# A change to a kernel

A Trainium2 kernel in Tile. Each change is traced through the code before it is run; then its result is given, and at the end why.

## The reference

~~~python
import numpy as np
import jax
import jax.numpy as jnp
def _softmax(x, axis=-1):
    return jax.nn.softmax(x, axis=axis)
def _gelu(x):
    return jax.nn.gelu(x, approximate=True)
def _silu(x):
    return jax.nn.silu(x)
def _sigmoid(x):
    return jax.nn.sigmoid(x)
def _layernorm(x, axis=-1, eps=1e-5):
    m = jnp.mean(x, axis=axis, keepdims=True)
    v = jnp.var(x, axis=axis, keepdims=True)
    return (x - m) / jnp.sqrt(v + eps)
def _scatter_add(tgt, idx, src, axis=0):
    return tgt.at[idx].add(src)
def _segment_sum(src, seg, n):
    return jax.ops.segment_sum(src, seg, n)
kernel_name = 'mk_conv_preact_d2_conv_nchw8_5b6c1f'
def setup_inputs(seed: int = 0):
    np.random.seed(seed)
    _w = jnp.asarray
    def _rec_inputs():
        import jax
        import jax.numpy as jnp
        _gk = jax.random.key(seed)
        x = 0.4999 + 0.2886 * jax.random.normal(jax.random.fold_in(_gk, 1), (32, 8, 256, 256), jnp.float32)
        return x
    x = _rec_inputs()
    def _L0_conv_setup():
        import jax, jax.numpy as jnp
        import numpy as np
        B, C_IN, C_OUT, HID, H, W = (32, 8, 8, 128, 256, 256)
        R, EPS, BETA, STEPS = (3.9, 0.3, 0.15, 15)
        GATE_HID = 8
        def _conv(x, w, b=None, groups=1):
            kh, kw = (w.shape[-2], w.shape[-1])
            y = jax.lax.conv_general_dilated(x, w, window_strides=(1, 1), padding=[(kh // 2, kh // 2), (kw // 2, kw // 2)], dimension_numbers=('NCHW', 'OIHW', 'NCHW'), feature_group_count=groups)
            if b is not None:
                y = y + b[None, :, None, None]
            return y
        key = jax.random.key(seed)
        ks = jax.random.split(key, 10)
        x = jax.random.uniform(ks[0], (B, C_IN, H, W), dtype=jnp.float32)
        K_raw = jnp.abs(jax.random.uniform(ks[1], (C_OUT, 1, 3, 3), dtype=jnp.float32))
        K_local = K_raw / K_raw.sum(axis=(-1, -2), keepdims=True)
        s = 0.05
        Wp = jax.random.normal(ks[2], (HID, C_IN, 3, 3), dtype=jnp.float32) * s
        bp = jax.random.normal(ks[3], (HID,), dtype=jnp.float32) * s
        Wu = jax.random.normal(ks[4], (C_OUT, HID, 1, 1), dtype=jnp.float32) * s
        bu = jax.random.normal(ks[5], (C_OUT,), dtype=jnp.float32) * s
        gate_in = C_IN + 2 * C_OUT
        Wg1 = jax.random.normal(ks[6], (GATE_HID, gate_in, 3, 3), dtype=jnp.float32) * s
        bg1 = jax.random.normal(ks[7], (GATE_HID,), dtype=jnp.float32) * s
        Wg2 = jax.random.normal(ks[8], (C_OUT, GATE_HID, 1, 1), dtype=jnp.float32) * s
        bg2 = jax.random.normal(ks[9], (C_OUT,), dtype=jnp.float32) * s
        return dict(x=x, K_local=K_local, Wp=Wp, bp=bp, Wu=Wu, bu=bu, Wg1=Wg1, bg1=bg1, Wg2=Wg2, bg2=bg2)
    _L0_conv_all = _L0_conv_setup()
    _L0_conv_in = {k: v for k, v in _L0_conv_all.items() if k in ('K_local', 'Wp', 'bp', 'Wu', 'bu', 'Wg1', 'bg1', 'Wg2', 'bg2', )}
    del _L0_conv_all
    def _L1_conv_setup():
        import jax
        import jax.numpy as jnp
        from jax import lax
        import numpy as np
        MAX_Q = 127.0
        def _quantize(v, scale):
            return jnp.clip(jnp.round(v * scale), -MAX_Q, MAX_Q)
        key = jax.random.key(seed)
        kx, kw, kb = jax.random.split(key, 3)
        x = jax.random.normal(kx, (32, 8, 384, 384), dtype=jnp.float32)
        weight = jax.random.normal(kw, (8, 8, 3, 3), dtype=jnp.float32) * 0.1
        bias = jax.random.normal(kb, (8,), dtype=jnp.float32) * 0.01
        return {'x': x, 'weight': weight, 'bias': bias}
    _L1_conv_all = _L1_conv_setup()
    _L1_conv_in = {k: v for k, v in _L1_conv_all.items() if k in ('weight', 'bias', )}
    del _L1_conv_all
    return {
        "x": x,
        "L0_conv_K_local": _L0_conv_in["K_local"],
        "L0_conv_Wp": _L0_conv_in["Wp"],
        "L0_conv_bp": _L0_conv_in["bp"],
        "L0_conv_Wu": _L0_conv_in["Wu"],
        "L0_conv_bu": _L0_conv_in["bu"],
        "L0_conv_Wg1": _L0_conv_in["Wg1"],
        "L0_conv_bg1": _L0_conv_in["bg1"],
        "L0_conv_Wg2": _L0_conv_in["Wg2"],
        "L0_conv_bg2": _L0_conv_in["bg2"],
        "L1_conv_weight": _L1_conv_in["weight"],
        "L1_conv_bias": _L1_conv_in["bias"],
    }
def reference(x, L0_conv_K_local, L0_conv_Wp, L0_conv_bp, L0_conv_Wu, L0_conv_bu, L0_conv_Wg1, L0_conv_bg1, L0_conv_Wg2, L0_conv_bg2, L1_conv_weight, L1_conv_bias):
    import jax
    import jax.numpy as jnp
    def _L0_conv_ref(x, K_local, Wp, bp, Wu, bu, Wg1, bg1, Wg2, bg2):
        import jax, jax.numpy as jnp
        import numpy as np
        B, C_IN, C_OUT, HID, H, W = (32, 8, 8, 128, 256, 256)
        R, EPS, BETA, STEPS = (3.9, 0.3, 0.15, 15)
        GATE_HID = 8
        def _conv(x, w, b=None, groups=1):
            kh, kw = (w.shape[-2], w.shape[-1])
            y = jax.lax.conv_general_dilated(x, w, window_strides=(1, 1), padding=[(kh // 2, kh // 2), (kw // 2, kw // 2)], dimension_numbers=('NCHW', 'OIHW', 'NCHW'), feature_group_count=groups)
            if b is not None:
                y = y + b[None, :, None, None]
            return y
        drive = x[:, :C_OUT]
        grid = drive
        for _ in range(STEPS):
            mapped = R * grid * (1.0 - grid)
            local = _conv(mapped, K_local, groups=C_OUT)
            physics = (1.0 - EPS) * mapped + EPS * local
            grid = (1.0 - BETA) * physics + BETA * drive
        cml_out = jnp.clip(grid, 0.0001, 1.0 - 0.0001)
        h = jax.nn.relu(_conv(x, Wp, bp))
        nca_out = jax.nn.sigmoid(_conv(h, Wu, bu))
        gin = jnp.concatenate([x, cml_out, nca_out], axis=1)
        g = jax.nn.sigmoid(_conv(jax.nn.relu(_conv(gin, Wg1, bg1)), Wg2, bg2))
        return g * cml_out + (1.0 - g) * nca_out
    def _L1_conv_ref(x, weight, bias):
        import jax
        import jax.numpy as jnp
        from jax import lax
        import numpy as np
        MAX_Q = 127.0
        def _quantize(v, scale):
            return jnp.clip(jnp.round(v * scale), -MAX_Q, MAX_Q)
        sx = MAX_Q / jnp.max(jnp.abs(x))
        sw = MAX_Q / jnp.max(jnp.abs(weight))
        qx = _quantize(x, sx)
        qw = _quantize(weight, sw)
        out_i32 = lax.conv_general_dilated(qx, qw, window_strides=(1, 1), padding=[(1, 1), (1, 1)], lhs_dilation=(1, 1), rhs_dilation=(1, 1), dimension_numbers=('NCHW', 'OIHW', 'NCHW'))
        out = out_i32 / (sx * sw)
        return out + bias[None, :, None, None]
    def _gn(v, G=4, eps=1e-5):
        B_, C_, H_, W_ = v.shape
        g = v.reshape(B_, G, C_ // G, H_, W_)
        m = jnp.mean(g, axis=(2, 3, 4), keepdims=True)
        s = jnp.var(g, axis=(2, 3, 4), keepdims=True)
        return ((g - m) / jnp.sqrt(s + eps)).reshape(v.shape)
    def _ln_c(v, eps=1e-6):
        m = jnp.mean(v, axis=1, keepdims=True)
        s = jnp.var(v, axis=1, keepdims=True)
        return (v - m) / jnp.sqrt(s + eps)
    def _ln_t(v, eps=1e-5):
        m = jnp.mean(v, axis=-1, keepdims=True)
        s = jnp.var(v, axis=-1, keepdims=True)
        return (v - m) / jnp.sqrt(s + eps)
    def _to_tokens(v):
        B_, C_, H_, W_ = v.shape
        return v.reshape(B_, C_, H_ * W_).transpose(0, 2, 1)
    def _from_tokens(t, like):
        B_, C_, H_, W_ = like.shape
        return t.transpose(0, 2, 1).reshape(B_, C_, H_, W_)
    x = x + _L0_conv_ref(_gn(x), L0_conv_K_local, L0_conv_Wp, L0_conv_bp, L0_conv_Wu, L0_conv_bu, L0_conv_Wg1, L0_conv_bg1, L0_conv_Wg2, L0_conv_bg2)
    x = x + _L1_conv_ref(_gn(x), L1_conv_weight, L1_conv_bias)
    return x
~~~

## The kernel

This version passes the check below. Parts that the changes do not touch are left out, as marked.

~~~python
from contextlib import ExitStack
import numpy as np
import concourse.bass as bass
import concourse.tile as tile
from concourse import mybir
from concourse._compat import with_exitstack
F32 = mybir.dt.float32
BF16 = mybir.dt.bfloat16
F32R = mybir.dt.float32r
AF = mybir.ActivationFunctionType
ALU = mybir.AluOpType
AX = mybir.AxisListType
DRAM = bass.MemoryType.DRAM
PSUM = bass.MemoryType.PSUM
P = 128
C = 8
H = W = 256
HID = 128
R_CML, EPS_CML, BETA, STEPS = 3.9, 0.3, 0.15, 15
GN_EPS = 1e-5
MAX_Q = 127.0
ROUND = 1.5 * 2.0**23
NB = 19
STEP = 14
PW = W + 2
PROWS = 268
ROW = 2 * C * PW
PART = PROWS * C * W
R4 = 32
NT = 9
TSTEP = 28
NJ = W // 4
# ... lines 33 to 57 stand in the diff
    for g in range(4):
        k[:, K_GRP + g] = c // 2 == g
    return k
def _patches(kl):
    q, r = np.arange(P) // R4, 2 * (np.arange(P) % 16) + np.arange(P) // 16 % 2
    dq, ky = q[:, None] - q[None, :], r[:, None] - r[None, :] + 1
    upper = (q >= 2)[:, None] & np.ones((P, P), bool)
    kxs = [dq + 2, dq, np.where(upper, dq - 2, dq + 4)]
    out, centre = np.zeros((P, kl.shape[0], 3, P), np.float32), np.zeros((P, 3, P), np.float32)
    for i, kx in enumerate(kxs):
        ok = (kx >= 0) & (kx <= 2) & (ky >= 0) & (ky <= 2)
        for c in range(kl.shape[0]):
            out[:, c, i, :] = np.where(ok, kl[c][ky.clip(0, 2), kx.clip(0, 2)], 0.0)
# ... lines 71 to 73 left out
def kernel_body(
# ... lines 75 to 82 left out
    wg1: bass.AP,
# ... lines 84 to 87 left out
    out: bass.AP,
):
    nc = tc.nc
    B = x.shape[0]
    V, S, G, T = nc.vector, nc.scalar, nc.gpsimd, nc.tensor
    def dram_ap(t, offset, dims):
# ... lines 94 to 101 stand in the diff
    junk = cp.tile([P, 2], F32, name="junk")
# ... lines 103 to 109 stand in the diff
    wp_lo = cp.tile([P, 3, HID], F32R, name="wp_lo")
    wu_z = cp.tile([HID, 56], F32, name="wu_z")
    bp_sb = cp.tile([P, 1], F32, name="bp_sb")
    bv = cp.tile([P, 4], F32, name="bv")
    sw = cp.tile([P, 1], F32, name="sw")
    mean_y = cp.tile([P, B], F32, name="mean_y")
    rstd_y = cp.tile([P, B], F32, name="rstd_y")
    dev_y = cp.tile([P, B], F32, name="dev_y")
    zt = cp.tile([P, 64], F32, name="zt")
    xp_s = [dp.tile([PROWS, 2, C, PW], F32, name=f"xp_s{i}") for i in range(NBUF)]
    gs_s = [dp.tile([3, PROWS, C, W], F32, name=f"gs_s{i}") for i in range(NBUF)]
    y_s = [dp.tile([PROWS, C, W], F32, name=f"y_s{b}") for b in range(B)]
    with tc.tile_pool(name="prep", bufs=1) as pp, tc.tile_pool(name="prep2", bufs=2) as pp2:
        kt = pp.tile([P, K_COLS], F32, name="kt")
        nc.sync.dma_start(kt, konst)
# ... lines 125 to 127 left out
        nc.sync.dma_start(gw, wg1)
# ... lines 129 to 133 left out
        nc.sync.dma_start(wp32, wp)
        V.tensor_copy(wp_hi, wp32)
        V.tensor_tensor(wp_lo, wp32, wp_hi.bitcast(F32), ALU.subtract)
        G.memset(wu_z, 0.0)
        nc.sync.dma_start(wu_z[:, 24:32], wu)
        nc.sync.dma_start(bp_sb, bp)
# ... lines 140 to 164 stand in the diff
        V.tensor_scalar(kc, kc, lin * (1.0 - EPS_CML), None, ALU.mult)
        for c in range(C):
            V.scalar_tensor_tensor(lw[:, c], lw[:, c], lin * EPS_CML, kc, ALU.mult, ALU.add)
        def blocks(dst, src, off):
            for dy in range(3):
                t = kt[:, K_M + dy * P : K_M + (dy + 1) * P].rearrange("p (r o) -> p r o", o=C)
                w = src[:, off(dy) : off(dy) + C].unsqueeze(1).to_broadcast([P, 16, C])
                if dy == 0:
                    V.tensor_tensor(dst.rearrange("p (r o) -> p r o", o=C), t, w, ALU.mult)
                else:
                    tmp = pp2.tile([P, P], F32, name="tmp", tag="tmp")
                    V.tensor_tensor(tmp.rearrange("p (r o) -> p r o", o=C), t, w, ALU.mult)
                    V.tensor_tensor(dst, dst, tmp, ALU.add)
        V.tensor_tensor(
            gw2.rearrange("p (r o) -> p r o", o=C),
            kt[:, K_M + P : K_M + 2 * P].rearrange("p (r o) -> p r o", o=C),
            g2.unsqueeze(1).to_broadcast([P, 16, C]),
            ALU.mult,
        )
        wmax = pp.tile([P, 1], F32, name="wmax")
        V.tensor_reduce(wmax, wl, AX.X, ALU.max, apply_absolute_value=True)
        wall = pp.tile([P, 1], F32, name="wall")
        G.partition_all_reduce(wall, wmax, P, bass.bass_isa.ReduceOp.max)
        V.reciprocal(sw, wall)
        V.tensor_scalar(sw, sw, MAX_Q, None, ALU.mult)
        V.tensor_scalar(wl, wl, sw, None, ALU.mult)
        V.tensor_scalar(wl, wl, ROUND, ROUND, ALU.add, ALU.subtract)
        V.tensor_scalar(wl, wl, MAX_Q, -MAX_Q, ALU.min, ALU.max)
        for dx in range(3):
            t32 = pp2.tile([P, P], F32, name="t32", tag="t32")
            blocks(t32, wl, lambda dy: (dy * 3 + dx) * C)
            V.tensor_copy(qw[:, dx, :], t32)
    with ExitStack() as one:
        one.enter_context(tc.manual_schedule(engines={mybir.EngineType.PE}))
# ... lines 199 to 215 stand in the diff
        d_a = [fixed([P, TU, NJ], f"d_a{i}") for i in range(4)]
        d_b = [fixed([P, TU, NJ + 1], f"d_b{i}") for i in range(4)]
        for t in m_a:
            G.memset(t[:, :, 0], 0.0)
            G.memset(t[:, :, NJ + 1], 0.0)
        for t in d_b:
            G.memset(t[:, :, 0], 0.0)
            G.memset(t[:, :, NJ], 0.0)
        def normalise(jobs):
            def begin(b, gs):
                xrs = []
                for g in gs:
                    xr = xp.tile([P, 2, 2, W], F32, name="xr", tag="xr")
                    nc.sync.dma_start(
                        xr.rearrange("p c h w -> p (c h) w"),
                        dram_ap(x, (b * C + 2 * g) * H * W, [[W, P], [P * W, 4], [1, W]]),
                    )
                    xrs.append(xr)
                return b, gs, xrs
            def take(b, gs, xrs):
                mv = st.tile([P, 2, 2], F32, name="mv", tag="mv")
                stats = st.tile([P, 2, 2, 6], F32, name="stats", tag="stats")
                for i, xr in enumerate(xrs):
                    for j in range(2):
                        V.bn_stats(stats[:, i, j, :], xr[:, j].rearrange("p h w -> p (h w)"))
                    V.bn_aggr(mv[:, i, :], stats[:, i].rearrange("p j s -> p (j s)"))
                return b, gs, xrs, mv
            def scale(b, gs, xrs, mv):
                n = len(gs)
                m = mean_x[:, b, gs[0] : gs[0] + n]
                pm = ps_c.tile([P, 512], F32, name="pm", tag="pt")
                T.matmul(pm[:, 0:n], avg, mv[:, :n, 0], start=True, stop=True)
                V.tensor_copy(m, pm[:, 0:n])
# ... lines 249 to 274 left out
            def end(b, gs, xrs, e):
# ... lines 276 to 278 left out
                rstd = rstd_x[:, b, gs[0] : gs[0] + n]
                V.tensor_scalar(rstd, pv[:, 0:n], GN_EPS, None, ALU.add)
                G.tensor_tensor(rstd, rstd, mhalf[:, 0:n], ALU.pow)
                for g, xr in zip(gs, xrs):
                    flat = xr.rearrange("p c h w -> p (c h w)")
# ... lines 284 to 299 left out
            ahead = None
            for job in [*jobs, None]:
# ... lines 302 to 307 left out
                ahead = take(*now) if job else None
                yield 0.5
        NG = B // GB
        ready = set()
        def lattice(g):
            def load(u):
                c, out, dmas = u % C, [], []
                assert all((u // C * GB + i, c // 2) in ready for i in range(GB))
                for s in range(2):
                    i = (2 * u + s) % 4
                    da, db = d_a[i], d_b[i]
                    for k in range(2):
                        src = gs_s[((u // C) * GB + 2 * s + k) % NBUF]
# ... lines 321 to 342 left out
            def store(b, c, fmt, t, k):
                dmas = []
                for q in range(4):
                    o = 1 if fmt == "b" and q == 0 else 0
                    phase = (q if fmt == "a" else (q + 3) % 4) * NJ
                    for odd in range(2):
                        part = R4 * q + 16 * odd
# ... lines 350 to 386 left out
            for c in range(C):
                u = g * C + c
                ds = units[u]
                for step in range(STEPS):
# ... lines 391 to 395 left out
                    for i, ts in enumerate(tiles):
# ... lines 397 to 402 left out
                        for part in range(3):
                            for s, a2b, n, pt in jobs:
# ... lines 405 to 409 left out
                                T.matmul(
                                    pt[half], lw[:, c, k, half], beside if part == 2 else own,
                                    start=part < 2, stop=part > 0,
                                )
                        for s, a2b, n, pt in jobs:
                            gt = gp.tile([P, 6 * (NJ + 1)], F32, name="gt", tag="gt")
                            gt = gt[:, : 6 * n].rearrange("p (t j) -> p t j", j=n)
                            d = ds[s][1 if a2b else 0]
                            V.scalar_tensor_tensor(gt, pt, FLOOR, d[:, ts, :], ALU.max, ALU.add)
                            if step == STEPS - 1:
                                V.tensor_scalar(d[:, ts, :], gt, 0.0001, 1.0 - 0.0001, ALU.max, ALU.min)
                                continue
                            to = m_b[s][:, ts, :] if a2b else m_a[s][:, ts, 1 : 1 + NJ]
                            V.scalar_tensor_tensor(to, gt, 1.0, gt, ALU.subtract, ALU.mult)
                            if a2b:
                                edge = m_b[s][:, ts, 0 : NJ + 1 : NJ]
                                G.tensor_tensor(
                                    edge, edge, junk.unsqueeze(1).to_broadcast([P, 6, 2]), ALU.mult
                                )
                        for s, a2b, n, pt in jobs:
                            for k in range(2):
                                if i != k + 1:
                                    continue
                                if step == STEPS - 1:
                                    b = g * GB + 2 * s + k
                                    later.extend(store(b, c, "b" if a2b else "a", ds[s][1 if a2b else 0], k))
                                elif not a2b:
                                    exchange(m_a[s], k)
                        if step == STEPS - 1 and u + 1 in units:
                            begin(units[u + 1], ts)
                        background(3)
                    yield 5.91
# ... lines 442 to 484 stand in the diff
                                stop=(dx == 2 and w is wp_lo),
                            )
# ... lines 487 to 509 stand in the diff
                        acc.rearrange("p (k j q) -> p k q j", k=2, q=4),
                        AF.Sigmoid, bias=bv[:, 2:3],
                    )
# ... lines 513 to 568 stand in the diff
            for i, t in enumerate((mean_x, rstd_x)):
                V.tensor_tensor(pick, t[:, b, :], grp, ALU.mult)
                V.tensor_reduce(sc[:, i : i + 1], pick, AX.X, ALU.add)
# ... lines 572 to 603 stand in the diff
        PARTS = (
            (1, slice(0, 256), slice(0, 256)),
            (0, slice(64, 256), slice(0, 192)),
            (0, slice(1, 64), slice(192, 255)),
            (2, slice(0, 192), slice(64, 256)),
# ... lines 609 to 720 stand in the diff
                yield from gen
        def together(main, t_main, filler, t_filler):
            done_m = done_f = 0.0
            for w in main:
                done_m += w
                while filler and done_f * t_main < done_m * t_filler:
# ... lines 727 to 730 left out
            if filler:
                for _ in filler:
                    pass
        def both(a, t_a, b, t_b):
            done_a = done_b = 0.0
            while a or b:
# ... lines 737 to 741 left out
                    done_a += w
                else:
                    w = next(b, None)
                    if w is None:
                        b = None
# ... lines 747 to 753 stand in the diff
                yield from f(b)
        units, later, issued, stored, sums = {}, [], [0], {}, []
        def after(g, gen):
            while issued[0] < stored[g]:
                yield 4.0
            yield from gen
        T_NCA, T_GATE, T_PREP, T_LATTICE = 520.0, 158.0, 34.0, 8 * 45 * 1.97
        for _ in prep(0, ((0,),)):
            pass
        for g in range(NG):
            fill, t = images(nca, g), T_NCA
            if g:
                fill, t = both(fill, t, after(g - 1, images(gate, g - 1)), T_GATE), t + T_GATE
# ... lines 767 to 773 stand in the diff
        for _ in images(gate, NG - 1):
            pass
        while sums:
            sums.pop(0)()
    with ExitStack() as two:
        two.enter_context(tc.manual_schedule())
        pool = lambda name, bufs, **kw: two.enter_context(
            tc.tile_pool(name=name, bufs=bufs, reuse_waits="tile", **kw)
# ... lines 782 to 784 left out
        def load(b):
            y = yp.tile([P, NB, W], F32, name="yb", tag="yb")
            (nc.sync if b < 4 else nc.scalar).dma_start(
                y, dram_ap(y_s[b], 0, [[W, P], [STEP * C * W, NB], [1, W]])
# ... lines 789 to 792 left out
        V.tensor_reduce(gmax, dev_y, AX.X, ALU.max)
        gall = sp.tile([P, 1], F32, name="gall")
        G.partition_all_reduce(gall, gmax, P, bass.bass_isa.ReduceOp.max)
        sx = sp.tile([P, 1], F32, name="sx")
        V.reciprocal(sx, gall)
        V.tensor_scalar(sx, sx, MAX_Q, None, ALU.mult)
        inv = sp.tile([P, 1], F32, name="inv")
        V.tensor_tensor(inv, sx, sw, ALU.mult)
        V.reciprocal(inv, inv)
        qs = sp.tile([P, B], F32, name="qs")
# ... lines 803 to 809 stand in the diff
            G.memset(t[:, :, PW - 1], 0.0)
        HALVES = ((0, 10), (10, NB))
        def scaled(b, y, h):
            h0, h1 = HALVES[h]
            t = tp.tile([P, 10, W], F32, name="tq", tag="tq")[:, : h1 - h0, :]
            V.tensor_scalar(
                t, y[:, h0:h1, :], mean_y[:, b : b + 1], qs[:, b : b + 1], ALU.subtract, ALU.mult
            )
            V.tensor_scalar(t, t, ROUND, ROUND - MAX_Q, ALU.add, ALU.max)
            return t
        def quantised(b, t, h):
            for k0, k1 in ((0, 10),) if h == 0 else ((0, 8), (8, 9)):
                V.tensor_scalar(
                    qt[b % 2][h][:, k0:k1, 1 : 1 + W], t[:, k0:k1, :], ROUND + MAX_Q, ROUND,
                    ALU.min, ALU.subtract,
                )
        def convolved(b, h):
            h0, h1 = HALVES[h]
            o = op.tile([P, 10, W], F32, name="ob", tag="ob")
            for k0 in range(0, h1 - h0, 2):
# ... lines 830 to 832 left out
                runs = [(0, n, qw)]
                if h0 + k0 == 0:
                    runs = [(0, 1, qwm[:, 0]), (1, n, qw)]
                elif h0 + k0 == NB - 1:
                    runs = [(0, 1, qwm[:, 1])]
                for i, j, w in runs:
                    for dx in range(3):
                        T.matmul(
                            pt[:, i:j, :], w[:, dx, :],
# ... lines 842 to 846 left out
        def store(queue, b, o, h, ks):
            for k in ks:
                rows = STEP if k < NB - 1 else 4
                queue.dma_start(
                    dram_ap(out, b * C * H * W + STEP * k * W, [[W, rows], [H * W, C], [1, W]]),
                    o[C : C + rows * C, k - HALVES[h][0], :],
                )
        last = None
        for b in range(B + 1):
# ... lines 856 to 860 left out
            if last:
                i, os_ = last
                yi = ys.pop(i)
                for h, (h0, h1) in enumerate(HALVES):
                    o = os_[h][:, : h1 - h0, :]
                    V.tensor_tensor(o, o, yi[:, h0:h1, :], ALU.add)
                store(nc.sync, i, os_[0], 0, range(0, 10))
                store(nc.sync, i, os_[1], 1, range(10, 13))
            done = last
            if b < B:
                last = b, [convolved(b, h) for h in range(2)]
            if done:
                i, os_ = done
# ... lines 874 to 878 left out
    L0_conv_Wg2, L0_conv_bg2, L1_conv_weight, L1_conv_bias,
):
    import concourse.bacc as bacc
    from concourse.bass_utils import run_bass_kernel_spmd
    a = np.asarray
# ... lines 884 to 894 stand in the diff
    for q in (0, 64):
        wp[q : q + 48] = np.stack([w24, w24], axis=1).reshape(48, 3, HID)
    bvec = np.stack([a(L0_conv_bg1), a(L0_conv_bg2), a(L0_conv_bu), a(L1_conv_bias)], axis=1)
    ins = {
        "x": a(x),
# ... lines 900 to 903 left out
        "wu": a(L0_conv_Wu).reshape(C, HID).T,
        "wg1": wg1,
        "wg2": rep(a(L0_conv_Wg2).reshape(C, C).T),
        "w1": rep(w1),
        "bp": a(L0_conv_bp).reshape(HID, 1),
        "bvec": rep(bvec),
    }
    ins = {k: np.ascontiguousarray(v) for k, v in ins.items()}
    nc = bacc.Bacc("TRN2", target_bir_lowering=False, num_devices=1)
    aps = [
        nc.dram_tensor(f"in_{k}_dram", v.shape, mybir.dt.from_np(v.dtype), kind="ExternalInput").ap()
        for k, v in ins.items()
    ]
    aps.append(nc.dram_tensor("out_0_dram", a(x).shape, F32, kind="ExternalOutput").ap())
# ... lines 918 to 921 left out
~~~

## The check

Each version is built for the chip and then run in the instruction-level simulator with its race detector on. The run must end, and the outputs must be finite and agree with the reference within bounds. A version can fail by a data race, a semaphore race, a deadlock, NaN or inf, wrong values, a read of memory that it has not written, or a refusal by the build. The simulator fills memory that was never written with NaN and refuses most reads of bytes that still belong to an earlier tile. Tile gives a tile its slot at its first write; tiles of one tag take their slots in the order in which the code first writes them, while other ready work may be reordered; a deadlock over slots is found when the kernel is built.

## Change 1, to the kernel above

~~~diff
--- before.py
+++ after.py
@@ -33,25 +33,18 @@
 GB = 4
 NBUF = 3 * GB
 FLOOR = -1.0e12
-K_M, K_SEL, K_MASK, K_JUNK, K_GRP = 0, 384, 768, 773, 775
-K_COLS = 779
-NG8 = 11
-NBH = 32
+K_M, K_SEL, K_MASK, K_JUNK, K_GRP = 0, 384, 512, 514, 516
+K_COLS = 520
+NT8 = 8
 def _constants():
     r, c = np.arange(P) // C, np.arange(P) % C
     k = np.zeros((P, K_COLS), np.float32)
     for dy in range(3):
         k[:, K_M + dy * P : K_M + (dy + 1) * P] = r[:, None] - r[None, :] == dy - 1
-    n = 2 * H * W
     same = (c[:, None] // 2) == (c[None, :] // 2)
-    i, ro = np.arange(P) // 32, np.arange(P) % 32 // C
-    full = ro < 3
-    valid = (full, full & (i < 3), full & ((i < 2) | ((i == 2) & (ro == 0))))
-    for j, (mask, cols) in enumerate(zip(valid, (20.0 * W, 1.0 * W, 1.0 * W))):
-        k[:, K_SEL + j * P : K_SEL + (j + 1) * P] = same * mask[:, None] * (cols / n)
-        k[:, K_MASK + j] = mask
-    k[:, K_MASK + 3] = r >= 1
-    k[:, K_MASK + 4] = r <= 4
+    k[:, K_SEL : K_SEL + P] = same / 32.0
+    k[:, K_MASK + 0] = r >= 1
+    k[:, K_MASK + 1] = r <= 4
     q = np.arange(P) // R4
     k[:, K_JUNK + 0] = q >= 1
     k[:, K_JUNK + 1] = q == 0
@@ -94,8 +87,8 @@
         return bass.AP(t.tensor, t.offset + offset, dims)
     cp = ctx.enter_context(tc.tile_pool(name="const", bufs=1))
     dp = ctx.enter_context(tc.tile_pool(name="scratch", bufs=1, space=DRAM))
-    masks = cp.tile([P, 5], F32, name="masks")
-    sel = cp.tile([P, 3, P], F32, name="sel")
+    masks = cp.tile([P, 2], F32, name="masks")
+    sel = cp.tile([P, P], F32, name="sel")
     avg = cp.tile([P, P], F32, name="avg")
     mhalf = cp.tile([P, 4], F32, name="mhalf")
     lw = cp.tile([P, C, 3, P], F32, name="lw")
@@ -103,7 +96,7 @@
     grp = cp.tile([P, 4], F32, name="grp")
     mean_x = cp.tile([P, B, 4], F32, name="mean_x")
     rstd_x = cp.tile([P, B, 4], F32, name="rstd_x")
-    gw = cp.tile([P, 3, NBH], F32, name="gw")
+    gw = cp.tile([96, 3, 96], F32, name="gw")
     gw2 = cp.tile([P, P], F32, name="gw2")
     qw = cp.tile([P, 3, P], BF16, name="qw")
     wp_hi = cp.tile([P, 3, HID], F32R, name="wp_hi")
@@ -140,25 +133,25 @@
         nc.sync.dma_start(bv, bvec)
         G.memset(zt, 0.0)
         borders = []
-        for t, at, n, w in (
-            *((t, 0, 2 * C, PW) for t in xp_s),
-            *((t, j * PART, C, W) for t in gs_s for j in range(3)),
-            *((t, 0, C, W) for t in y_s),
+        for t, at, n, w, rows in (
+            *((t, 0, 2 * C, PW, ((0, 1), (257, 1))) for t in xp_s),
+            *((t, j * PART, C, W, ((0, 1), (257, 1))) for t in gs_s for j in range(3)),
+            *((t, 0, C, W, ((0, 1), (257, 5), (262, 5), (267, 1))) for t in y_s),
         ):
             k = 64 if w == W else 43
-            for row, m in ((0, 1), (257, 5), (262, 5), (267, 1)):
+            for row, m in rows:
                 borders.append(
                     (
                         dram_ap(t, at + row * n * w, [[w, m * n], [k, w // k], [1, k]]),
                         zt[: m * n, :k].unsqueeze(1).to_broadcast([m * n, w // k, k]),
                     )
                 )
-        for _ in range(4 * GB):
+        for _ in range(2 * NBUF):
             nc.scalar.dma_start(*borders.pop(0))
-        V.tensor_copy(masks, kt[:, K_MASK : K_MASK + 5])
+        V.tensor_copy(masks, kt[:, K_MASK : K_MASK + 2])
         V.tensor_copy(junk, kt[:, K_JUNK : K_JUNK + 2])
         V.tensor_copy(grp, kt[:, K_GRP : K_GRP + 4])
-        V.tensor_copy(sel, kt[:, K_SEL : K_SEL + 3 * P].rearrange("p (j m) -> p j m", m=P))
+        V.tensor_copy(sel, kt[:, K_SEL : K_SEL + P])
         G.memset(avg, 1.0 / P)
         G.memset(mhalf, -0.5)
         lin = -R_CML * (1.0 - BETA)
@@ -199,17 +192,14 @@
         pool = lambda name, bufs, **kw: one.enter_context(
             tc.tile_pool(name=name, bufs=bufs, reuse_waits="tile", **kw)
         )
-        hp, xp, sp2, gp, gip = pool("hp", 12), pool("xp", 4), pool("sp2", 1), pool("gp", 3), pool("gip", 2)
-        st, imp, wk, wk1, np_ = pool("st", 2), pool("imp", 3), pool("wk", 2), pool("wk1", 2), pool("np", 1)
+        hp, xp, sp2, gp, gip = pool("hp", 8), pool("xp", 3), pool("sp2", 1), pool("gp", 3), pool("gip", 2)
+        st, imp, wk, np_ = pool("st", 2), pool("imp", 2), pool("wk", 2), pool("np", 1)
         ps_c, ps_a = pool("ps_c", 6, space=PSUM), pool("ps_a", 2, space=PSUM)
         fixed = lambda shape, name, dt=F32: np_.tile(shape, dt, name=name)
         hi, lo = fixed([P, 2, 2, PW], "hi", F32R), fixed([P, 2, 2, PW], "lo", F32R)
-        mixes = [fixed([P, 3, 2, W], f"mix{i}") for i in range(2)]
         for t in (hi, lo):
             for w in (0, PW - 1):
                 G.memset(t[:, :, :, w].bitcast(F32), 0.0)
-        for t in mixes:
-            G.memset(t, 0.0)
         TU = 2 * NT
         m_a = [fixed([P, TU, NJ + 2], f"m_a{i}") for i in range(2)]
         m_b = [fixed([P, TU, NJ + 1], f"m_b{i}") for i in range(2)]
@@ -442,43 +432,27 @@
             stored[g] = issued[0] + len(later)
             if g == NG - 1:
                 background(len(later))
-        ROWS = ((2, 4, 10, 12, 3, 5, 11, 13), (1, 6, 8, 14, 7, 9))
-        FIRST, LAST = (2, 4, 10, 12), (1, 7, 9, 14)
-        RUNS = (
-            (((2, 4, 0),), ((10, 4, 0),)),
-            (((6, 2, 0), (1, 1, 2)), ((8, 2, 0), (14, 1, 2))),
-        )
-        def rows(b, p, part):
-            im = imp.tile([P, 2, 4, PW], F32R, name="im", tag="im")
-            if p == 9:
+        ORDER = ((0, 4, 1, 5), (2, 6, 3, 7))
+        def rows(b, t):
+            im = imp.tile([P, 2, 8, PW], F32R, name="im", tag="im")
+            for k in range(2):
                 for q in range(2):
                     nc.sync.dma_start(
-                        im.bitcast(F32)[64 * q : 64 * q + 48, 0, :2, :],
-                        dram_ap(xp_s[b % NBUF], (252 + 2 * q) * ROW, [[PW, 48], [ROW, 2], [1, PW]]),
+                        im.bitcast(F32)[64 * q : 64 * q + 48, k],
+                        dram_ap(
+                            xp_s[b % NBUF], (32 * t + 16 * k + 8 * q) * ROW, [[PW, 48], [ROW, 8], [1, PW]]
+                        ),
                     )
-                return im
-            for q, runs in enumerate(RUNS[part]):
-                for first, n, at in runs:
-                    for k in range(2):
-                        nc.sync.dma_start(
-                            im.bitcast(F32)[64 * q : 64 * q + 48, k, at : at + n, :],
-                            dram_ap(
-                                xp_s[b % NBUF],
-                                (28 * p + STEP * k + first - 1) * ROW,
-                                [[PW, 48], [ROW, n], [1, PW]],
-                            ),
-                        )
             return im
         loaded = {}
         def nca(b):
             def hidden(pair):
                 phs = [ps_c.tile([P, 512], F32, name="ph", tag="pt") for _ in pair]
-                n = pair[0].shape[1] * W
                 for dx in range(3):
                     for w in (wp_hi, wp_lo):
                         for i, (ph, rhs) in enumerate(zip(phs, pair)):
                             T.matmul(
-                                ph[:, :n].rearrange("p (h w) -> p h w", w=W),
+                                ph.rearrange("p (h w) -> p h w", w=W),
                                 w[64 * i : 64 * i + 48, dx, :],
                                 rhs[:, :, dx : dx + W],
                                 start=(dx == 0 and w is wp_hi),
@@ -487,23 +461,18 @@
                 hs = []
                 for ph in phs:
                     h = hp.tile([P, 512], F32, name="h", tag="h")
-                    S.activation(h[:, :n], ph[:, :n], AF.Relu, bias=bp_sb)
+                    S.activation(h, ph, AF.Relu, bias=bp_sb)
                     hs.append(h)
                 return hs
-            def place(acc, rr, h, cols, first, last):
-                g, i = rr // 4, rr % 4
-                T.matmul(
-                    acc[32 * g : 32 * g + 32, :cols], wu_z[:, 24 - 8 * i : 56 - 8 * i], h,
-                    start=first, stop=last,
-                )
-            def products(acc, part, hs):
-                for rr in ROWS[part]:
-                    place(acc, rr, hs[rr], 512, rr in FIRST, rr in LAST)
             pend = done = None
             def drain():
-                acc, p, part, hs = pend
-                products(acc, part, hs)
-                if part == 1:
+                acc, t, i, hs = pend
+                for g in range(4):
+                    T.matmul(
+                        acc[32 * g : 32 * g + 32], wu_z[:, 24 - 8 * i : 56 - 8 * i], hs[4 * g + i],
+                        start=(i == 0), stop=(i == 3),
+                    )
+                if i == 3:
                     o = wk.tile([P, 2, W], F32, name="nca", tag="nca", bufs=2)
                     S.activation(
                         o.rearrange("p k (q j) -> p k q j", q=4),
@@ -513,56 +482,33 @@
                     return (
                         dram_ap(
                             gs_s[b % NBUF],
-                            2 * PART + (2 * STEP * p + 1) * C * W,
-                            [[W, STEP * C], [STEP * C * W, 2], [1, W]],
+                            2 * PART + (32 * t + 1) * C * W,
+                            [[W, P], [16 * C * W, 2], [1, W]],
                         ),
-                        o[C : 15 * C],
+                        o,
                     )
-            ahead = loaded.pop(b, None) or rows(b, 0, 0)
-            for p in range(9):
-                for part in range(2):
-                    im = ahead
-                    ahead = rows(b, p + part, 1 - part)
+            ahead = loaded.pop(b, None) or rows(b, 0)
+            for t in range(NT8):
+                im = ahead
+                acc = ps_a.tile([P, 512], F32, name="acc", tag="acc")
+                for i in range(4):
                     hs = {}
-                    for i in range(4 - part):
-                        two = hidden([im[64 * q : 64 * q + 48, :, i, :] for q in range(2)])
-                        for q, runs in enumerate(RUNS[part]):
-                            first, n, at = runs[0] if i < runs[0][1] else runs[1]
-                            hs[first + i - at] = two[q]
-                        if i == 1 and pend:
-                            if done:
-                                nc.sync.dma_start(*done)
-                            done = drain()
-                            pend = None
-                            yield 4.8
-                        elif i == 1 or i == 3 - part:
-                            yield 1.4 * (i % 2 + 1)
-                    if part == 0:
-                        acc = ps_a.tile([P, 512], F32, name="acc", tag="acc")
-                    pend = (acc, p, part, hs)
-            im = ahead
-            if all((b + 1, g) in ready for g in range(4)):
-                loaded[b + 1] = rows(b + 1, 0, 0)
-            two = hidden([im[64 * q : 64 * q + 48, 0, :2, :] for q in range(2)])
-            yield 1.4
-            if done:
-                nc.sync.dma_start(*done)
-            nc.sync.dma_start(*drain())
-            yield 2.0
-            acc = ps_a.tile([P, 512], F32, name="acc", tag="acc")
-            for rr in (1, 4, 2, 3):
-                i = rr - 1
-                place(acc, rr, two[i // 2][:, (i % 2) * W : (i % 2) * W + W], W, rr in (1, 4), rr in (3, 4))
-            o = wk.tile([P, 2, W], F32, name="nca", tag="nca", bufs=2)
-            S.activation(
-                o[:40, 0, :].rearrange("p (q j) -> p q j", q=4),
-                acc[:40, :W].rearrange("p (j q) -> p q j", q=4),
-                AF.Sigmoid, bias=bv[:40, 2:3],
-            )
-            nc.sync.dma_start(
-                dram_ap(gs_s[b % NBUF], 2 * PART + 253 * C * W, [[W, 4 * C], [1, W]]), o[C : 5 * C, 0, :]
-            )
-            yield 0.5
+                    for n in (i, i + 4):
+                        hs[n], hs[n + 8] = hidden([im[64 * q : 64 * q + 48, :, n, :] for q in range(2)])
+                    if i == 2:
+                        if done:
+                            nc.sync.dma_start(*done)
+                        if t < NT8 - 1:
+                            ahead = rows(b, t + 1)
+                        elif all((b + 1, g) in ready for g in range(4)):
+                            loaded[b + 1] = rows(b + 1, 0)
+                    if pend:
+                        done = drain()
+                    pend = (acc, t, i, hs)
+                    yield 3.7
+            done = drain()
+            yield 0.9
+            nc.sync.dma_start(*done)
         def scales(b):
             sc = st.tile([P, 3], F32, name="sc", tag="sc")
             pick = st.tile([P, 4], F32, name="pick", tag="pick")
@@ -572,32 +518,34 @@
             V.reciprocal(sc[:, 2:3], sc[:, 1:2])
             return sc
         def stage(b, t):
-            gin = gip.tile([P, 8, W], F32, name="gin", tag="gin")
-            for j in range(3):
+            src = gs_s[b % NBUF]
+            gin = gip.tile([96, 8, W], F32, name="gin", tag="gin")
+            for j in range(2):
                 nc.sync.dma_start(
-                    gin[40 * j : 40 * j + 40],
-                    dram_ap(gs_s[b % NBUF], j * PART + 24 * t * C * W, [[W, 40], [3 * C * W, 8], [1, W]]),
+                    gin[48 * j : 48 * j + 48],
+                    dram_ap(src, j * PART + 32 * t * C * W, [[W, 48], [4 * C * W, 8], [1, W]]),
                 )
-            mix = mixes[(NG8 * b + t) % 2]
-            for i in range(8):
+            gnc = gip.tile([96, 4, W], F32, name="gnc", tag="gnc")
+            for h in range(2):
                 nc.sync.dma_start(
-                    mix[32 * (i // 2) : 32 * (i // 2) + 24, :, i % 2, :],
-                    dram_ap(
-                        gs_s[b % NBUF], (24 * t + 3 * i + 1) * C * W, [[W, 24], [PART, 3], [1, W]]
-                    ),
+                    gnc[48 * h : 48 * h + 48],
+                    dram_ap(src, 2 * PART + (32 * t + 4 * h) * C * W, [[W, 48], [8 * C * W, 4], [1, W]]),
                 )
-            return gin, mix
-        natural = lambda t: t.rearrange("p k (j q) -> p k q j", q=4)
-        phased = lambda t: t.rearrange("p k (q j) -> p k q j", q=4)
-        def arrange(sc, gin, mix):
-            d = wk1.tile([P, 2, W], F32, name="d", tag="d")
-            f = wk1.tile([P, 2, W], F32, name="f", tag="f")
-            G.tensor_tensor(natural(d), phased(mix[:, 1]), phased(mix[:, 2]), ALU.subtract)
-            S.activation(
-                natural(f), phased(mix[:, 0]), AF.Identity, bias=sc[:, 0:1], scale=sc[:, 2:3]
-            )
-            G.tensor_tensor(natural(f), natural(f), phased(mix[:, 2]), ALU.add)
-            return gin, d, f
+            mix = gip.tile([P, 3, 2, W], F32, name="mix", tag="mix")
+            for k in range(2):
+                nc.sync.dma_start(
+                    mix[:, :, k, :],
+                    dram_ap(src, (32 * t + 16 * k + 1) * C * W, [[W, P], [PART, 3], [1, W]]),
+                )
+            return gin, gnc, mix
+        flat = lambda t: t.rearrange("p k w -> p (k w)")
+        def arrange(sc, mix):
+            d = wk.tile([P, 512], F32, name="d", tag="d", bufs=1)
+            f = wk.tile([P, 512], F32, name="f", tag="f", bufs=1)
+            G.tensor_tensor(d, flat(mix[:, 1]), flat(mix[:, 2]), ALU.subtract)
+            S.activation(f, flat(mix[:, 0]), AF.Identity, bias=sc[:, 0:1], scale=sc[:, 2:3])
+            G.tensor_tensor(f, f, flat(mix[:, 2]), ALU.add)
+            return d, f
         staged = {}
         def begin_gate(b):
             return scales(b), stage(b, 0)
@@ -609,112 +557,96 @@
             (2, slice(192, 255), slice(1, 64)),
         )
         def gate(b):
-            st_a = st.tile([P, 10, 6], F32, name="st_a", tag="st_a")
-            st_b = st.tile([P, 2, 6], F32, name="st_b", tag="st_b")
-            mx = st.tile([P, 12], F32, name="mx", tag="mx")
-            mn = st.tile([P, 12], F32, name="mn", tag="mn")
+            stats = st.tile([P, NT8, 6], F32, name="st_y", tag="st_y")
+            mx = st.tile([P, NT8], F32, name="mx", tag="mx")
+            mn = st.tile([P, NT8], F32, name="mn", tag="mn")
             def finish(t, r1, d, f):
                 pg = ps_c.tile([P, 512], F32, name="pg", tag="pt")
                 for i in range(4):
                     col = slice(32 * i, 32 * i + 32)
                     T.matmul(pg[col], gw2[:, col], r1, start=True, stop=True)
-                y = wk.tile([P, 2, W], F32, name="gate", tag="gate", bufs=2)
-                S.activation(
-                    natural(y), phased(pg.rearrange("p (k w) -> p k w", w=W)), AF.Sigmoid, bias=bv[:, 1:2]
+                gt = wk.tile([P, 512], F32, name="gate", tag="gate", bufs=1)
+                S.activation(gt, pg, AF.Sigmoid, bias=bv[:, 1:2])
+                V.tensor_tensor(gt, gt, d, ALU.mult)
+                y = wk.tile([P, 512], F32, name="y", tag="y", bufs=2)
+                V.tensor_tensor(
+                    y.rearrange("p (k j q) -> p k q j", k=2, q=4),
+                    gt.rearrange("p (k q j) -> p k q j", k=2, q=4),
+                    f.rearrange("p (k q j) -> p k q j", k=2, q=4),
+                    ALU.add,
                 )
-                V.tensor_tensor(y, y, d, ALU.mult)
-                V.tensor_tensor(y, y, f, ALU.add)
-                to_store = []
-                for i in range(4):
-                    row = 24 * t + 6 * i
-                    for k, n in ((0, 2),) if row + 6 <= H else ((0, 1), (1, 1)):
-                        rows = min(3, H - row - 3 * k)
-                        if rows > 0:
-                            to_store.append(
-                                (
-                                    dram_ap(
-                                        y_s[b],
-                                        (row + 3 * k + 1) * C * W,
-                                        [[W, rows * C], [3 * C * W, n], [1, W]],
-                                    ),
-                                    y[32 * i : 32 * i + rows * C, k : k + n, :],
-                                )
-                            )
-                for k, n in ((0, 2),) if t < NG8 - 1 else ((0, 1), (1, 1)):
-                    part = y[:, k : k + n, :].rearrange("p k w -> p (k w)")
-                    V.bn_stats(st_a[:, t, :] if n == 2 else st_b[:, k, :], part)
-                    V.tensor_reduce(mx[:, t + k : t + k + 1], part, AX.X, ALU.max)
-                    V.tensor_reduce(mn[:, t + k : t + k + 1], part, AX.X, ALU.min)
-                return to_store
-            def put(dmas):
-                for d in dmas:
-                    nc.sync.dma_start(*d)
-            last, done = None, ()
+                V.bn_stats(stats[:, t, :], y)
+                V.tensor_reduce(mx[:, t : t + 1], y, AX.X, ALU.max)
+                V.tensor_reduce(mn[:, t : t + 1], y, AX.X, ALU.min)
+                return (
+                    dram_ap(y_s[b], (32 * t + 1) * C * W, [[W, P], [16 * C * W, 2], [1, W]]),
+                    y.rearrange("p (k w) -> p k w", w=W),
+                )
+            last = done = None
             if b not in staged:
                 staged[b] = begin_gate(b)
                 yield 2.0
-                sc, one = staged[b]
-                staged[b] = sc, arrange(sc, *one)
             sc, ahead = staged.pop(b)
-            for t in range(NG8):
-                gin, d, f = ahead
-                if last:
-                    put(done)
-                    done = finish(*last)
+            for t in range(NT8):
+                gin, gnc, mix = ahead
                 pa = ps_a.tile([P, 512], F32, name="pa", tag="acc")
                 three = pa.rearrange("p (k w) -> p k w", w=W)
                 for n, (dx, to, of) in enumerate(PARTS):
                     for i in range(4):
                         T.matmul(
-                            three[32 * i : 32 * i + 32, :, to], gw[:120, dx, :],
-                            gin[:120, 2 * i : 2 * i + 2, of],
-                            start=(n == 0), stop=(n == len(PARTS) - 1),
+                            three[32 * i : 32 * i + 32, :, to], gw[:, dx, :32], gin[:, i::4, of],
+                            start=(n == 0), stop=False,
                         )
-                r1 = wk.tile([P, 512], F32, name="r1", tag="r1")
+                if last:
+                    if done:
+                        nc.sync.dma_start(*done)
+                    done = finish(*last)
+                yield 2.6 + 0.9 * bool(last)
+                for n, (dx, to, of) in enumerate(PARTS):
+                    for i in range(2):
+                        T.matmul(
+                            three[64 * i : 64 * i + 64, :, to], gw[:, dx, 32:], gnc[:, i::2, of],
+                            start=False, stop=(n == len(PARTS) - 1),
+                        )
+                r1 = wk.tile([P, 512], F32, name="r1", tag="r1", bufs=1)
                 S.activation(r1, pa, AF.Relu, bias=bv[:, 0:1])
-                last = (t, r1, d, f)
-                if t < NG8 - 1:
-                    ahead = arrange(sc, *stage(b, t + 1))
+                last = (t, r1, *arrange(sc, mix))
+                if t < NT8 - 1:
+                    ahead = stage(b, t + 1)
                 elif (b + 1) % GB:
-                    sc, one = begin_gate(b + 1)
-                    staged[b + 1] = sc, arrange(sc, *one)
+                    staged[b + 1] = begin_gate(b + 1)
                 if sums:
                     sums.pop(0)()
-                yield 3.5
-            put(done)
+                yield 1.3
+            if done:
+                nc.sync.dma_start(*done)
             done = finish(*last)
             yield 0.9
-            put(done)
-            means_of = st.tile([P, 3, 2], F32, name="means_of", tag="means_of")
-            e = st.tile([P, 3], F32, name="e2", tag="e2")
+            nc.sync.dma_start(*done)
+            mv = st.tile([P, 2], F32, name="mv_y", tag="mv_y")
+            e = st.tile([P, 1], F32, name="e2", tag="e2")
             m, rstd = mean_y[:, b : b + 1], rstd_y[:, b : b + 1]
-            def total(parts):
+            def total(a):
                 pm = ps_c.tile([P, 512], F32, name="pm", tag="pt")
-                for j in range(3):
-                    T.matmul(pm[:, 0:1], sel[:, j], parts(j), start=(j == 0), stop=(j == 2))
+                T.matmul(pm[:, 0:1], sel, a, start=True, stop=True)
                 return pm[:, 0:1]
             def gather():
-                V.bn_aggr(means_of[:, 0, :], st_a.rearrange("p k s -> p (k s)"))
-                for j in range(2):
-                    V.bn_aggr(means_of[:, 1 + j, :], st_b[:, j, :])
+                V.bn_aggr(mv, stats.rearrange("p k s -> p (k s)"))
             def means():
-                V.tensor_copy(m, total(lambda j: means_of[:, j, 0:1]))
-                V.tensor_scalar(e, means_of[:, :, 0], m, None, ALU.subtract)
+                V.tensor_copy(m, total(mv[:, 0:1]))
+                V.tensor_tensor(e, mv[:, 0:1], m, ALU.subtract)
                 V.tensor_tensor(e, e, e, ALU.mult)
-                V.tensor_tensor(e, e, means_of[:, :, 1], ALU.add)
+                V.tensor_tensor(e, e, mv[:, 1:2], ALU.add)
             def deviations():
-                V.tensor_scalar(rstd, total(lambda j: e[:, j : j + 1]), GN_EPS, None, ALU.add)
+                V.tensor_scalar(rstd, total(e), GN_EPS, None, ALU.add)
                 G.tensor_tensor(rstd, rstd, mhalf[:, 0:1], ALU.pow)
-                d = st.tile([P, 2, 3], F32, name="dv", tag="dv")
-                for i, (t, op) in enumerate(((mx, ALU.max), (mn, ALU.min))):
-                    V.tensor_reduce(d[:, i, 0:1], t[:, 0:10], AX.X, op)
-                    V.tensor_copy(d[:, i, 1:3], t[:, 10:12])
+                d = st.tile([P, 2], F32, name="dv", tag="dv")
+                V.tensor_reduce(d[:, 0:1], mx, AX.X, ALU.max)
+                V.tensor_reduce(d[:, 1:2], mn, AX.X, ALU.min)
                 V.tensor_scalar(d, d, m, None, ALU.subtract)
-                V.tensor_scalar(d[:, 1], d[:, 1], -1.0, None, ALU.mult)
-                V.tensor_tensor(d[:, 0], d[:, 0], d[:, 1], ALU.max)
-                V.tensor_tensor(d[:, 0], d[:, 0], masks[:, 0:3], ALU.mult)
-                V.tensor_reduce(d[:, 1, 0:1], d[:, 0], AX.X, ALU.max)
-                V.tensor_tensor(dev_y[:, b : b + 1], d[:, 1, 0:1], rstd, ALU.mult)
+                V.tensor_scalar(d[:, 1:2], d[:, 1:2], -1.0, None, ALU.mult)
+                V.tensor_tensor(d[:, 0:1], d[:, 0:1], d[:, 1:2], ALU.max)
+                V.tensor_tensor(dev_y[:, b : b + 1], d[:, 0:1], rstd, ALU.mult)
             sums.extend((gather, means, deviations))
         def chain(*gens):
             for gen in gens:
@@ -747,7 +679,7 @@
                         continue
                     done_b += w
                 yield w
-        def prep(g, groups=((0, 1), (2, 3))):
+        def prep(g, groups=((0,), (1,), (2,), (3,))):
             return normalise([(b, gs) for gs in groups for b in range(g * GB, g * GB + GB)])
         def images(f, g):
             for b in range(g * GB, g * GB + GB):
@@ -767,7 +699,7 @@
             if g + 1 < NG:
                 fill, t = both(fill, t, prep(g + 1), T_PREP), t + T_PREP
             if g == 0:
-                fill, t = chain(prep(0, ((1,), (2, 3))), fill), t + 30.0
+                fill, t = chain(prep(0, ((1,), (2,), (3,))), fill), t + 30.0
             together(lattice(g), T_LATTICE, fill, t)
             while borders:
                 nc.sync.dma_start(*borders.pop(0))
@@ -803,7 +735,7 @@
         V.tensor_scalar(qs, rstd_y, sx, None, ALU.mult)
         qwm = sp.tile([P, 2, 3, P], BF16, name="qwm")
         for i in range(2):
-            V.tensor_scalar(qwm[:, i], qw, masks[:, 3 + i : 4 + i], None, ALU.mult)
+            V.tensor_scalar(qwm[:, i], qw, masks[:, i : i + 1], None, ALU.mult)
         qt = [[qp.tile([P, n, PW], BF16, name=f"qt{i}{j}") for j, n in enumerate((10, 9))] for i in range(2)]
         for t in (*qt[0], *qt[1]):
             G.memset(t[:, :, 0], 0.0)
@@ -884,11 +816,14 @@
     rep = lambda v: np.tile(v, (16, 1))
     kloc, kcen = _patches(a(L0_conv_K_local).reshape(C, 3, 3))
     g5 = a(L0_conv_Wg1).reshape(C, 3, C, 3, 3).transpose(1, 3, 2, 4, 0)
-    wg1 = np.zeros((P, 3, NBH), np.float32)
-    for src in range(3):
-        for out_row in range(3):
-            at = 40 * src + C * out_row
-            wg1[at : at + 24, :, C * out_row : C * out_row + C] = g5[src].reshape(24, 3, C)
+    wg1 = np.zeros((96, 3, 96), np.float32)
+    for ro in range(4):
+        for src in range(2):
+            at = 48 * src + C * ro
+            wg1[at : at + 24, :, C * ro : C * ro + C] = g5[src].reshape(24, 3, C)
+        for h in range(2):
+            at, to = 48 * h + C * ro, 32 + 32 * h + C * ro
+            wg1[at : at + 24, :, to : to + C] = g5[2].reshape(24, 3, C)
     w1 = a(L1_conv_weight).transpose(1, 2, 3, 0).reshape(C, 72)
     w24 = a(L0_conv_Wp).transpose(2, 1, 3, 0)
     wp = np.zeros((P, 3, HID), np.float32)
~~~

### Trace

1. The hunks, in order.
 - Constants: `K_SEL` becomes one 128-column block, there are two masks, and `NT8 = 8`.
 - Const tiles: `masks` [P,2], `sel` [P,P], `gw` [96,3,96].
 - Borders: `xp_s` and `gs_s` get rows 0 and 257 only, and `2 * NBUF` entries are popped early.
 - Pools: `hp` 12→8, `xp` 4→3, `imp` 3→2, and `wk1` and `mixes` go.
 - `rows`/`nca`: eight 32-row tiles, new `im`, `acc`, `pend` and `done` handling.
 - `stage`/`arrange`: `gin`, `gnc` and `mix` in `gip`.
 - `gate`: split matmuls, `y`, and statistics over `NT8` tiles.
 - `prep`: single-group jobs.
 - Phase two: `masks` index.
 - Host: `wg1` is (96,3,96).

2. Constants. 384+128=512, then masks 512..514, junk 514..516, grp 516..520, so `K_COLS = 520` agrees. A group has 2 channels × 16 rows = 32 partitions, each with 8·512 values, so `same / 32.0` averages equal counts. `masks[:, i : i + 1]` with i=0,1 gives r≥1 and r≤4, which were columns 3 and 4 before. Closed.

3. Borders. `xp_s` has 12 buffers × 2 rows = 24 entries, and `2 * NBUF` = 24, so every xp border is written before `prep(0, ...)`. The highest xp row read is 32·7+16+8+7+2=257, so rows 258..267 are not needed. The `gs_s` borders follow at the latest in `while borders` after the first lattice, before gate(0), which starts in g=1. The gate's highest row is 224+28+5=257 for `gin` and 224+4+24+5=257 for `gnc`. `y_s` keeps all its rows. Closed.

4. Space, per partition.
 - Const: sel −1024 and gw +768 give −256.
 - hp −8192, xp −4096.
 - gip: gnc 2·4096 and mix 2·6144 give +20480.
 - imp: 2·16512=33024 against 3·8256=24768, +8256.
 - wk: nca 2, d, f, gate, r1 one each, y 2 is 8·2048=16384, against wk+wk1 of 20480, −4096.
 - `mixes` −12288.
 - The sum is −192 before the smaller `st` tiles, so the total does not grow.
 - PSUM stays 6+2 banks. Closed.

5. `im` and hidden rows. Partitions 0..47 and 64..111 are written and exactly these are read, with weights `w[64 * i : 64 * i + 48]`. `hs[n], hs[n + 8]` for n = i, i+4 gives keys i, i+4, i+8, i+12. At i=0 these are 0,4,8,12, and `drain` reads `hs[4 * g + i]`, which are the same keys. The `wu_z` window puts the eight real columns at 8i, so row 4g+i lands on partitions 32g+8i. `start=(i == 0)` clears quadrant g of the bank only, since per the Trainium skill's PSUM page the zero region is bank × quadrants written, and the later i accumulate. Correct.

6. Slots. Are eight `h` slots enough? Four belong to `pend` and four to the new `hs`. The drain follows and frees four before the next i. At the end everything is drained. `im` holds current and next: at t+1, i=2 the slot of tile t was last read at t, i=3. Enough. For `acc`, the first write of tile t comes at i=1, after the sigmoid of tile t−1 at i=0. `pa` takes the other slot and is read by `r1` before the next `pa`. Two slots do, and no cycle appears.

7. Does every nca result reach DRAM? The writer of source 2 in `gs_s` is the tuple that `drain` returns. `drain` returns it only under `if i == 3:` and otherwise falls through, returning None. The caller is:
 `if pend: done = drain()`
 which runs at every i. The store is `if i == 2: if done: nc.sync.dma_start(*done)`.
 - t=0: i=0 has pend None. i=1 drains (0,0), so done=None. i=2 finds `if done` false, then drains (0,1), None. i=3 drains (0,2), None. pend=(0,3).
 - t=1: i=0 drains (0,3), done=tuple for rows 1..32. i=1 drains (1,0), done=None and the tuple is lost. i=2: `if done` is false, so no DMA.
 - t=4: i=0 gets the tuple for tile 3, i=1 overwrites it with None, and again nothing is issued.
 - t=7: the tuple of tile 6 is lost in the same way. After the loop `done = drain()` drains (7,3) and `nc.sync.dma_start(*done)` stores rows 225..256.
 So only one of the eight tiles per image is stored. Part 2 of `gs_s`, rows 1..224, has no nca writer.

8. Could other code write those bytes? The borders for j=2 write rows 0 and 257 only. The lattice `load` and `store` lines are partly left out, but the sigmoid output `o` is sent nowhere except through this tuple. Source 0 is the drive and source 1 the lattice result, as `mix[:, 0]`, `mix[:, 1]` and `mix[:, 2]` are used. Nothing printed fills part 2, and the earlier code stored it only from nca. The suspicion stands.

9. Who reads them? `stage(b, 0)` loads `gnc` from `2 * PART + (32 * t + 4 * h) * C * W`. For t=0, h=0 that is row 0 (zero) and rows 1..5 (never written). `mix[:, 2]` loads rows 1..32 of part 2. These bytes hold the simulator's NaN. `G.tensor_tensor(d, flat(mix[:, 1]), flat(mix[:, 2]), ALU.subtract)` and the `gnc` matmuls into `pa` depend on them, and then `f`, `y`, the statistics, `dev_y` and the output.

10. Gate arithmetic, for completeness. `gw` rows 48·src+8·ro+24 ≤ 96. `gin[:, i::4]` gives rows 4i+ro and +16 on partitions 32i+8ro. `gnc[:, i::2]` with 64 output columns gives rows 8i+4h+ro on 64i+32h+8ro. Both match `y`'s `[[W, P], [16 * C * W, 2], ...]`. The first full-width `start` sets every column's bit, so `start=False` adds. `y` is put in natural order by the add with `(j q)`. Sound.

11. `prep` with single groups holds one `xr` per job with three slots, where four slots served two per job. Group 0 still comes first, so `ready` is filled in the order the lattice asserts. The chunk order in the left-out part of `normalise` is not visible, but demand per job falls. No fault.

12. Verdict. The build, space, slots and races show nothing. The lost `done` is certain on every schedule: seven of eight nca tiles per image are never stored, so the gate of image 0 loads bytes that nothing wrote. The root is a never-written read (the neighbouring class). DRAM scratch is partly written, so the fault should surface through the NaN fill at the first compute on `mix` or `gnc`. The forecast is NaN on the way, with the unwritten-read class the close alternative.

Verdict before the run: it produces NaN or inf (chance of passing: 3 in 100).

### Result

The version produced NaN or inf.

~~~text
NonfiniteError: gs_s0_94 has 47104 nan elements, 95.83333333333334%
~~~

## Trying a fix

Step 7 found this. The 47104 NaN elements, 95.83 % of a 49152-element `gnc` load (48·4·256) from `gs_s0_94`, leave 2048: border row 0's eight channels (step 9, t=0, h=0). The repair must keep the tuple through None returns until `i == 2`.

~~~diff
--- before.py
+++ after.py
@@ -504,5 +504,5 @@
                             loaded[b + 1] = rows(b + 1, 0)
                     if pend:
-                        done = drain()
+                        done = drain() or done
                     pend = (acc, t, i, hs)
                     yield 3.7
~~~

At t≥1, i=0 the drain supplies the tuple of tile t−1, i=1 keeps it, i=2 stores it, and the next i=0 replaces it; the tail stores tile 7. That is eight stores per image, each once. The two `nca` slots suffice, since each store precedes the next sigmoid, and no space is added. The remaining risk is a fault the NaN hid in the gate's split matmuls, the new statistics or phase two, though recounting their rows shows none. Chance of passing: 86 in 100.

The patched version passed the check.

The run confirms that the tuple now survives until `i == 2` and that no fault the NaN hid fails the check; the patched version was not run on a chip. The patch cures the fault and gives up nothing of the change. Issuing `done` before every `drain()` call would be another place to mend. The message names only the buffer, so that the reported read is the `gnc` load is likely, not stated.

## Why change 1 failed

The deciding rule is the code's own: a pending store must be issued before the variable that holds it gets another value. Before the change, `if done:` with its DMA stood directly in front of `done = drain()`, so a None returned for `part == 0` replaced only a tuple already issued. The change makes the assignment on every trip that finds a `pend`, and the issue on only one trip in four.

The NaN fill is the checker's way of showing it. A chip would be harmed too (not run): the code would feed old DRAM contents to the gate and the blend.

The trace in hindsight. The forecast was right. Step 7 decided it, by running i=0 to i=2 and finding the tuple overwritten.

Step 12 is off in "should surface through the NaN fill at the first compute on `mix` or `gnc`": the message names the DRAM buffer `gs_s0_94`, and its count fits the `gnc` load itself.

Step 9 is false in "that is row 0 (zero) and rows 1..5": the load has four blocks, so rows 8–13, 16–21 and 24–29 are read as well.

Step 8 rested partly on left-out `store` lines. If the read is that load, the result settles the doubt for its rows: nothing else had filled them, and the row 0 border was in place. Step 11 rested on left-out `normalise` lines; the patched version keeps that code and passed.

To carry over. When a helper that returns a pending store only on some calls is called on every trip, run one full period by hand and check that no call overwrites the pending value, with None or with another store, before the trip that issues it.
